# A change to a kernel

A Trainium2 kernel in raw Bass. Each change is traced through the code before it is run; then its result is given, and at the end why.

## The inputs

From the reference program:

~~~python
kernel_name = 'mk_adj_preln_d1_adj_r2_3eb7bd'
_drawn_inputs = setup_inputs
def setup_inputs(seed: int=0):
    np.random.seed(seed)
    _w = jnp.asarray
    def _rec_inputs():
        import jax
        import jax.numpy as jnp
        _gk = jax.random.key(seed)
        x = -0.0002928 + 1 * jax.random.normal(jax.random.fold_in(_gk, 1), (4096, 256), jnp.float32)
        _w = (1.0 + jnp.arange(4096, dtype=jnp.float32)) ** (-0.5)
        _w = _w / _w.mean()
        _pij = jnp.clip(0.000976562 * _w[:, None] * _w[None, :], 0.0, 1.0)
        _a = jax.random.uniform(jax.random.fold_in(_gk, 2), (4096, 4096)) < _pij
        adj = _a.astype(jnp.int32)
        return (x, adj)
    x, adj = _rec_inputs()
    def _L0_gnn_setup():
        import jax, jax.numpy as jnp
        import numpy as np
        N, D_IN, D_OUT = (4096, 256, 256)
        key = jax.random.key(seed)
        ks = jax.random.split(key, 8)
        scale_in = 1.0 / np.sqrt(D_IN)
        scale_cat = 1.0 / np.sqrt(2 * D_OUT)
        return {'x': jax.random.normal(ks[0], (N, D_IN), dtype=jnp.float32), 'adj': jax.random.randint(ks[1], (N, N), 0, 2, dtype=jnp.int32), 'W_self': jax.random.uniform(ks[2], (D_IN, D_OUT), jnp.float32, -scale_in, scale_in), 'b_self': jax.random.uniform(ks[3], (D_OUT,), jnp.float32, -scale_in, scale_in), 'W_nb': jax.random.uniform(ks[4], (D_IN, D_OUT), jnp.float32, -scale_in, scale_in), 'b_nb': jax.random.uniform(ks[5], (D_OUT,), jnp.float32, -scale_in, scale_in), 'W_comb': jax.random.uniform(ks[6], (2 * D_OUT, D_OUT), jnp.float32, -scale_cat, scale_cat), 'b_comb': jax.random.uniform(ks[7], (D_OUT,), jnp.float32, -scale_cat, scale_cat)}
    _L0_gnn_all = _L0_gnn_setup()
    _L0_gnn_in = {k: v for k, v in _L0_gnn_all.items() if k in ('W_self', 'b_self', 'W_nb', 'b_nb', 'W_comb', 'b_comb')}
    del _L0_gnn_all
    return {'x': x, 'adj': adj, 'L0_gnn_W_self': _L0_gnn_in['W_self'], 'L0_gnn_b_self': _L0_gnn_in['b_self'], 'L0_gnn_W_nb': _L0_gnn_in['W_nb'], 'L0_gnn_b_nb': _L0_gnn_in['b_nb'], 'L0_gnn_W_comb': _L0_gnn_in['W_comb'], 'L0_gnn_b_comb': _L0_gnn_in['b_comb']}
def setup_inputs(seed=0):
    import zlib
    import numpy as np
    out = dict(_drawn_inputs(seed))
    spreads = {}
    factors = {'L0_gnn_b_self': 5.977, 'L0_gnn_b_nb': 5.284, 'L0_gnn_b_comb': 3.14}
    for name, (base, spread) in spreads.items():
        noise = np.random.default_rng([zlib.crc32(name.encode()), seed]).standard_normal(out[name].shape)
        drawn = base * np.exp(spread * noise) if base else spread * noise
        out[name] = jnp.asarray(drawn.astype(out[name].dtype))
    for name, factor in factors.items():
        out[name] = (out[name] * factor).astype(out[name].dtype)
    return out
~~~

## The kernel

This version passes the check below. Parts that the changes do not touch are left out, as marked.

~~~python
from contextlib import ExitStack
import concourse.bass as bass
from concourse import mybir
ALU = mybir.AluOpType
ACT = mybir.ActivationFunctionType
F32 = mybir.dt.float32
F16 = mybir.dt.float16
I32 = mybir.dt.int32
P = 128
EPS = 1e-5
LIMIT = 1024.0
H_SCALE = 1024.0
MAGNITUDE = 0x7FFFFFFF
EXPONENT = 0x7F800000
INVERSE = 254 << 23
TINY = 1e-30
STEEP = 32.0
WARM_UP = 12
PAIRS = 16
GROUPS = 8
BLOCKS = 4
UNITS = BLOCKS * GROUPS
COLS = 512
RAWS = 4
RING = 3
A11, A12, A21, A22, S1, S4, S2, S3 = range(8)
T1, T2, T3, T4, B21, B22, B11, B12 = range(8)
P1, P6, P7, P5, P2, P4, P3 = range(7)
PRODUCTS = ((P1, A11, B11), (P6, S2, T2), (P7, S3, T3), (P5, S1, T1), (P2, A12, B21), (P4, A22, T4), (P3, S4, B22))
BOTTOM_FIRST = ((1, 0), (1, 1), (0, 0), (0, 1))
def gnn_kernel(nc, x_nat, x_t, adj_t, w_self_t, w_nb_t, w_comb, b_hidden, b_comb, out):
    D = 256
    KC = D // P
    rd_dram = nc.dram_tensor("rd_dram", (BLOCKS, 2, COLS), F32, kind="Internal").ap()
    with ExitStack() as ctx:
        def sb(name, shape, dt):
            return ctx.enter_context(nc.sbuf_tensor(name, shape, dt))
        def psum(name):
            return ctx.enter_context(nc.psum_tensor(name, [P, COLS], F32))
        def sem(name):
            return ctx.enter_context(nc.semaphore(name))
        xs = sb("xs", [P, GROUPS, 1024], F32)
        ops = sb("ops", [P, 7, PAIRS, 2, P], F16)
        ops_b12 = sb("ops_b12", [P, 2, 2, 2, P], F16)
        raw = sb("raw", [P, RAWS, 4 * COLS], I32)
        mask = sb("mask", [P, RING, 8, 2 * COLS], F16)
        parts = sb("parts", [P, 2, 8, 2, P], F32)
        h_t = sb("h_t", [P, 2, 2, 2, 2, 2, P], F16)
        counts = sb("counts", [P, 2, COLS], F16)
        counts_pair = sb("counts_pair", [P, 2, COLS], F16)
        ws_split = sb("ws_split", [P, 2, KC, D], F16)
        wn = sb("wn", [P, KC, D], F32)
# ... lines 53 to 70 left out
        ones_column = sb("ones_column", [P, 1], F16)
# ... lines 72 to 77 left out
        stage = mask[:, RING - 1, :, :].rearrange("p s n -> p (s n)").bitcast(F32)
# ... lines 79 to 86 left out
        late = parts[:, :, :, :, :].rearrange("p r o s n -> p (r o s n)")
        x_out = late[:, 0:2048].rearrange("p (h e n) -> p h e n", h=2, e=2)
        comb_1 = late[:, 2048:2560]
        comb_2 = late[:, 2560:3072]
        comb_3 = late[:, 3072:3584]
        comb_4 = late[:, 3584:4096]
        chunks = ((comb_1, comb_3), (comb_2, comb_4))
        rdeg_wide = h_t[:, 0].rearrange("p d e s q n -> p (d e s q n)").bitcast(F32).rearrange("p (e n) -> p e n", e=2)
        bank = [psum(f"bank{i}") for i in range(7)]
        misc = psum("misc")
        def nb_bank(b, k):
            return misc if b < BLOCKS - 1 or k == 0 else bank[(P1, P6, P7)[k - 1]]
        ps_wn, ps_ws, ps_colsum, ps_cols = (bank[P7], bank[P5]), (bank[P2], bank[P4]), bank[P3], misc
# ... lines 100 to 104 left out
        ht_landed = [sem(f"ht_landed{i}") for i in range(2)]
        xt_landed = sem("xt_landed")
# ... lines 107 to 116 left out
        wn_ready = sem("wn_ready")
        abs_ready = sem("abs_ready")
        colsum_ready = sem("colsum_ready")
        share_ready = sem("share_ready")
# ... lines 121 to 138 left out
        h_ready = sem("h_ready")
        t1_ready = sem("t1_ready")
        t2_ready = sem("t2_ready")
        t_ready = sem("t_ready")
        high_ready = sem("high_ready")
        low_ready = sem("low_ready")
        converted = sem("converted")
        s1_ready = sem("s1_ready")
        s2_ready = sem("s2_ready")
        s3_ready = sem("s3_ready")
        s4_ready = sem("s4_ready")
        pair_counted = sem("pair_counted")
        counted = sem("counted")
        unit_done = sem("unit_done")
# ... lines 153 to 155 left out
        product_done = [sem(f"product_done{i}") for i in range(6)]
# ... lines 157 to 159 left out
        p1_ready = sem("p1_ready")
        u2_ready = sem("u2_ready")
        u3_ready = sem("u3_ready")
        u4_ready = sem("u4_ready")
        c22_ready = sem("c22_ready")
        c11_ready = sem("c11_ready")
        c21_ready = sem("c21_ready")
        c12_ready = sem("c12_ready")
        scaled_ready = sem("scaled_ready")
# ... lines 169 to 173 left out
        def _(sp):
            def load_x(g):
                sp.dma_start(xs[:, g, :], x_nat[g]).then_inc(x_landed[g], 16)
            def load_raw(step):
                if step >= RAWS:
                    sp.wait_ge(converted, step - RAWS + 1)
                sp.dma_start(raw[:, step % RAWS, :], adj_t[step]).then_inc(raw_landed[step % RAWS], 16)
            wc_dram = w_comb.rearrange("(c p) n -> p c n", p=P)
            load_x(0)
            sp.dma_start(wn_t, w_nb_t.rearrange("(c p) n -> p c n", p=P)).then_inc(wn_landed, 16)
            sp.dma_start(wc[:, KC:2 * KC, :], wc_dram[:, KC:2 * KC, :]).then_inc(wn_landed, 16)
            load_x(1)
            sp.dma_start(ws_t, w_self_t.rearrange("(c p) n -> p c n", p=P)).then_inc(ws_landed, 16)
            sp.dma_start(wc[:, 0:KC, :], wc_dram[:, 0:KC, :]).then_inc(ws_landed, 16)
            sp.dma_start(b_cols[:, :], b_hidden).then_inc(biases_landed, 16)
            sp.dma_start(b_comb_cols[:, :], b_comb).then_inc(biases_landed, 16)
            load_raw(0)
            load_raw(1)
            load_x(2)
            load_raw(2)
            load_x(3)
            load_raw(3)
            for g in range(4, GROUPS):
                load_x(g)
            for step in range(RAWS, 2 * UNITS):
                load_raw(step)
        @block.gpsimd
        def _(pool):
            def normaliser(g):
                pool.wait_ge(moments_ready, g + 1)
                m = moments[:, g]
                nc.gpsimd.tensor_tensor(mean_sum[:], m[:, :, 1], m[:, :, 4], ALU.add)
# ... lines 206 to 237 left out
            nc.gpsimd.memset(first[0:1, :], 1.0).then_inc(first_ready, 1)
            pool.wait_ge(first_ready, 1)
            for g in range(GROUPS):
                normaliser(g)
            pool.wait_ge(low_ready, GROUPS)
            pool.dma_start(x_out, x_t[0]).then_inc(xt_landed, 16)
            for b in range(BLOCKS):
                pool.wait_ge(rdeg_ready, b + 1)
                pool.dma_start(rd_dram[b].rearrange("e (p c) -> p e c", p=P),
                               rdeg[:, :].rearrange("p (e c) -> p e c", e=2)).then_inc(rd_stored, 16)
                if b == 0:
                    pool.wait_ge(self_done, GROUPS - 1)
                pool.wait_ge(rd_stored, 16 * (b + 1))
                pool.dma_start(rdeg_wide, rd_dram[b:b + 1].rearrange("b e n -> b (e n)").broadcast_to([P, 2 * COLS])
                               .rearrange("p (e n) -> p e n", e=2)).then_inc(rd_landed, 16)
                for k, (side, half) in enumerate(BOTTOM_FIRST):
                    pool.wait_ge(out_ready, 4 * b + k + 1)
                    pool.dma_start(out[b][:, half, side, :], x_out[:, half, side, :]).then_inc(stored, 16)
                pool.wait_ge(stored, 64 * (b + 1))
                if b < BLOCKS - 1:
                    pool.dma_start(x_out, x_t[b + 1]).then_inc(xt_landed, 16)
        @block.scalar
        def _(act):
            def normalise(g):
                act.wait_ge(shift_ready, g + 1)
                if g >= 2:
                    act.wait_ge(low_ready, g - 1)
                for s in range(2):
                    for side in range(2):
                        k = 2 * s + side
                        o = B21 if side else B11
                        last = nc.scalar.activation(
                            parts[:, g % 2, o:o + 2, s, :],
                            xs[:, g, k * D:(k + 1) * D].rearrange("p (h n) -> p h n", h=2), ACT.Relu,
                            bias=shift[:, g, k:k + 1], scale=rstd[:, g, k:k + 1])
                last.then_inc(h_ready, 1)
            def take_high(g):
                act.wait_ge(t_ready, g + 1)
                if g >= 2:
                    act.wait_ge(ht_landed[g % 2], 64 * (g // 2))
                nc.scalar.copy(ops[:, :, 2 * g:2 * g + 2, 0, :], parts[:, g % 2, 0:7, :, :])
                nc.scalar.copy(ops_b12[:, g % 2, :, 0, :], parts[:, g % 2, B12, :, :]).then_inc(high_ready, 1)
            def transpose_h(g):
                act.wait_ge(low_ready, g + 1)
                if g >= 2:
                    act.wait_ge(self_done, g - 1)
                for half, side, o in ((0, 0, B11), (1, 0, B12), (0, 1, B21), (1, 1, B22)):
                    source = ops_b12[:, g % 2] if o == B12 else ops[:, o, 2 * g:2 * g + 2, :, :]
                    act.dma_start_transpose(h_t[:, g % 2, half, side].rearrange("p s q n -> p (s q) n"),
                                            source.rearrange("p s q n -> p (s q n)")).then_inc(ht_landed[g % 2], 16)
            def convert(step):
                u, s = step // 2, step % 2
                act.wait_ge(raw_landed[step % RAWS], 16 * (step // RAWS + 1))
                if u >= RING:
                    act.wait_ge(unit_done, u - RING + 1)
                if u == RING - 1:
                    act.wait_ge(ws_ready, 1)
                    act.wait_ge(cols_ready, 2)
                nc.scalar.activation(mask[:, u % RING, A11:A22 + 1, s * COLS:(s + 1) * COLS],
                                     raw[:, step % RAWS, :].rearrange("p (q n) -> p q n", q=4), ACT.Sigmoid,
                                     bias=steep_bias[:], scale=2 * STEEP).then_inc(converted, 1)
            def take_self(g, half):
                act.wait_ge(self_done, g + 1) if half else act.wait_ge(self_half_done, g + 1)
                nc.scalar.activation(xs[:, g, half * COLS:(half + 1) * COLS], misc[:, :], ACT.Identity,
                                     bias=bias[:, half:half + 1], scale=unscale_cols[:, half:half + 1]
                                     ).then_inc(s_ready, 1)
            def take_p1(b):
                act.wait_ge(product_done[P1], b + 1)
                nc.scalar.copy(comb_1, bank[P1][:, :]).then_inc(p1_ready, 1)
            act.wait_ge(steep_ready, 1)
            nc.scalar.activation(unscale_cols[:, 0:1], steep_bias[:], ACT.Sigmoid)
            act.wait_ge(wn_folded, 1)
            for c in range(KC):
                last = nc.scalar.copy(wn[:, c, :], ps_wn[c][:, 0:D])
# ... lines 312 to 330 left out
            for u in range(GROUPS, UNITS):
# ... lines 332 to 334 left out
                if u % GROUPS == 1:
                    take_p1(u // GROUPS - 1)
# ... lines 337 to 341 left out
            take_p1(BLOCKS - 1)
        @block.vector
        def _(dve):
            def take_moments(g):
                dve.wait_ge(x_landed[g], 16)
                for k in range(4):
                    last = nc.vector.bn_stats(moments[:, g, k, :], xs[:, g, k * D:(k + 1) * D])
                last.then_inc(moments_ready, 1)
            def b_side(g):
                f = parts[:, g % 2]
                dve.wait_ge(h_ready, g + 1)
                nc.vector.tensor_tensor(f[:, T1], f[:, B12], f[:, B11], ALU.subtract).then_inc(t1_ready, 1)
                nc.vector.tensor_tensor(f[:, T3], f[:, B22], f[:, B12], ALU.subtract)
                dve.wait_ge(t1_ready, g + 1)
                nc.vector.tensor_tensor(f[:, T2], f[:, B22], f[:, T1], ALU.subtract).then_inc(t2_ready, 1)
                dve.wait_ge(t2_ready, g + 1)
                nc.vector.tensor_tensor(f[:, T4], f[:, B21], f[:, T2], ALU.subtract).then_inc(t_ready, 1)
            def take_low(g):
                dve.wait_ge(high_ready, g + 1)
                t = slice(2 * g, 2 * g + 2)
                nc.vector.tensor_tensor(ops[:, :, t, 1, :], parts[:, g % 2, 0:7, :, :], ops[:, :, t, 0, :], ALU.subtract)
                nc.vector.tensor_tensor(ops_b12[:, g % 2, :, 1, :], parts[:, g % 2, B12, :, :],
                                        ops_b12[:, g % 2, :, 0, :], ALU.subtract).then_inc(low_ready, 1)
            def a_side(u):
                m = mask[:, u % RING]
                dve.wait_ge(converted, 2 * u + 2)
                nc.vector.tensor_tensor(m[:, S1], m[:, A21], m[:, A22], ALU.add).then_inc(s1_ready, 1)
                nc.vector.tensor_tensor(m[:, S3], m[:, A11], m[:, A21], ALU.subtract).then_inc(s3_ready, 1)
                dve.wait_ge(s1_ready, u + 1)
                nc.vector.tensor_tensor(m[:, S2], m[:, S1], m[:, A11], ALU.subtract).then_inc(s2_ready, 1)
                dve.wait_ge(s2_ready, u + 1)
                nc.vector.tensor_tensor(m[:, S4], m[:, A12], m[:, S2], ALU.subtract).then_inc(s4_ready, 1)
                first_of_block = u % GROUPS == 0
                target = counts if first_of_block else counts_pair
                if first_of_block and u > 0:
                    dve.wait_ge(deg_summed, u // GROUPS)
                dve.wait_ge(s4_ready, u + 1)
                nc.vector.tensor_tensor(target[:, :, :], m[:, S1:S4 + 1, 0:COLS], m[:, S1:S4 + 1, COLS:2 * COLS],
                                        ALU.add).then_inc(pair_counted, 1)
                dve.wait_ge(pair_counted, u + 1)
                if not first_of_block:
                    nc.vector.tensor_tensor(counts[:, :, :], counts[:, :, :], counts_pair[:, :, :],
                                            ALU.add).then_inc(counted, 1)
            def degree(b):
                dve.wait_ge(deg_summed, b + 1)
                nc.vector.tensor_scalar(deg[:], misc[:, 0:8], 1.0, H_SCALE, ALU.max, ALU.mult).then_inc(deg_taken, 1)
                dve.wait_ge(deg_taken, b + 1)
                if b > 0:
                    dve.wait_ge(rd_stored, 16 * b)
                nc.vector.reciprocal(rdeg[:], deg[:]).then_inc(rdeg_ready, 1)
            def combine(b):
                def done(i):
                    dve.wait_ge(product_done[i], b + 1)
                dve.wait_ge(p1_ready, b + 1)
                done(P6)
                nc.vector.tensor_tensor(comb_3, bank[P6][:, :], comb_1, ALU.add).then_inc(u2_ready, 1)
                done(P7)
                dve.wait_ge(u2_ready, b + 1)
                nc.vector.tensor_tensor(comb_2, bank[P7][:, :], comb_3, ALU.add).then_inc(u3_ready, 1)
                done(P5)
                dve.wait_ge(u3_ready, b + 1)
                nc.vector.tensor_tensor(comb_4, bank[P5][:, :], comb_2, ALU.add).then_inc(c22_ready, 1)
                nc.vector.tensor_tensor(comb_3, bank[P5][:, :], comb_3, ALU.add).then_inc(u4_ready, 1)
                done(P2)
                nc.vector.tensor_tensor(comb_1, bank[P2][:, :], comb_1, ALU.add).then_inc(c11_ready, 1)
                done(P4)
                dve.wait_ge(c22_ready, b + 1)
                nc.vector.tensor_tensor(comb_2, bank[P4][:, :], comb_2, ALU.add).then_inc(c21_ready, 1)
                dve.wait_ge(unit_done, GROUPS * (b + 1))
                dve.wait_ge(u4_ready, b + 1)
                nc.vector.tensor_tensor(comb_3, bank[P3][:, :], comb_3, ALU.add).then_inc(c12_ready, 1)
            def scale(b):
                dve.wait_ge(rd_landed, 16 * (b + 1))
                dve.wait_ge(c22_ready, b + 1)
                nc.vector.tensor_tensor(comb_4, comb_4, rdeg_wide[:, 1, :], ALU.mult).then_inc(scaled_ready, 1)
                dve.wait_ge(c21_ready, b + 1)
                nc.vector.tensor_tensor(comb_2, comb_2, rdeg_wide[:, 1, :], ALU.mult).then_inc(scaled_ready, 1)
                dve.wait_ge(c11_ready, b + 1)
                nc.vector.tensor_tensor(comb_1, comb_1, rdeg_wide[:, 0, :], ALU.mult).then_inc(scaled_ready, 1)
                dve.wait_ge(c12_ready, b + 1)
                nc.vector.tensor_tensor(comb_3, comb_3, rdeg_wide[:, 0, :], ALU.mult).then_inc(scaled_ready, 1)
            def finish(b, k):
                side, half = BOTTOM_FIRST[k]
                own = xs[:, 2 * b:2 * b + 2, half * COLS + side * D:half * COLS + (side + 1) * D]
                target = x_out[:, half, side, :]
                dve.wait_ge(nb_done, 4 * b + k + 1)
                nc.vector.tensor_tensor(own, nb_bank(b, k)[:, :].rearrange("p (g n) -> p g n", g=2), own,
                                        ALU.add).then_inc(pre_ready, 1)
                dve.wait_ge(xt_landed, 16 * (b + 1))
                dve.wait_ge(pre_ready, 4 * b + k + 1)
                nc.vector.scalar_tensor_tensor(out=target.rearrange("p (g n) -> p g n", g=2), in0=own, scalar=0.0,
                                               in1=target.rearrange("p (g n) -> p g n", g=2),
                                               op0=ALU.max, op1=ALU.add).then_inc(out_ready, 1)
# ... lines 435 to 439 left out
            for c in range(KC):
                last = nc.vector.tensor_scalar(abs_ws[:, c, :].bitcast(I32), ps_ws[c][:, 0:D].bitcast(I32),
                                               MAGNITUDE, None, ALU.bitwise_and)
            last.then_inc(abs_ready, 1)
            b_side(0)
            dve.wait_ge(colsum_ready, 1)
            nc.vector.tensor_scalar(share, ps_colsum[:, 0:D], TINY, 1.0 / LIMIT,
                                    ALU.max, ALU.mult).then_inc(share_ready, 1)
            dve.wait_ge(share_ready, 1)
            nc.vector.tensor_scalar(unscale.bitcast(I32), share.bitcast(I32), EXPONENT, None,
                                    ALU.bitwise_and).then_inc(unscale_ready, 1)
# ... lines 451 to 461 left out
            nc.vector.tensor_scalar(unscale_cols[:, :], ps_cols[:, 2:4], 1.0 / H_SCALE, None,
                                    ALU.mult).then_inc(cols_ready, 1)
            dve.wait_ge(ws_high_ready, 1)
            nc.vector.tensor_tensor(ws_split[:, 1], ws_scaled, ws_split[:, 0], ALU.subtract).then_inc(ws_ready, 1)
            for u in range(GROUPS):
                if u + 1 < GROUPS:
                    b_side(u + 1)
                a_side(u)
# ... lines 470 to 473 left out
            for b in range(BLOCKS):
                if b < BLOCKS - 1:
                    a_side(GROUPS * (b + 1))
                degree(b)
                combine(b)
                if b < BLOCKS - 1:
                    a_side(GROUPS * (b + 1) + 1)
                scale(b)
                for k in range(4):
                    if b < BLOCKS - 1:
                        a_side(GROUPS * (b + 1) + 2 + k)
                    finish(b, k)
                if b < BLOCKS - 1:
                    a_side(GROUPS * (b + 1) + 6)
                    a_side(GROUPS * (b + 1) + 7)
        @block.tensor
        def _(pe):
            def fold(w_t, offset, target, c):
                for m in range(KC):
                    last = nc.tensor.matmul(target[c][:, 0:D], w_t[:, m, c * P:(c + 1) * P], wc[:, offset + m, :],
                                            start=(m == 0), stop=(m == KC - 1))
                return last
            def product(u, i):
                p, slot, o = PRODUCTS[i]
                b, g = u // GROUPS, u % GROUPS
                for s in range(2):
                    t = 2 * g + s
                    for part in range(2):
                        last = nc.tensor.matmul(bank[p][:, :], ops[:, o, t, part, :],
                                                mask[:, u % RING, slot, s * COLS:(s + 1) * COLS],
                                                start=(g == 0 and s == 0 and part == 0),
                                                stop=(g == GROUPS - 1 and s == 1 and part == 1))
                if p == P3:
                    last.then_inc(unit_done, 1)
                elif g == GROUPS - 1:
                    last.then_inc(product_done[p], 1)
            def self_half(g, half):
                for c in range(KC):
                    for part in range(2):
                        for w_part in range(2):
                            last = nc.tensor.matmul(
                                misc[:, :], ws_split[:, w_part, c, half * P:(half + 1) * P],
                                h_t[:, g % 2, c, :, :, part, :].rearrange("p e s n -> p (e s) n"),
                                start=(c == 0 and part == 0 and w_part == 0),
                                stop=(c == KC - 1 and part == 1 and w_part == 1))
                last.then_inc(self_done if half else self_half_done, 1)
            def degrees(b):
                pe.wait_ge(pair_counted, GROUPS * (b + 1))
                pe.wait_ge(counted, (GROUPS - 1) * (b + 1))
                for side in range(2):
                    for c in range(4):
                        target = misc[:, 4 * side + c:4 * side + c + 1]
                        last = nc.tensor.matmul(target, counts[:, 0, c::4], ones_column[:], start=True, stop=(side == 1))
                        if side == 0:
                            last = nc.tensor.matmul(target, counts[:, 1, c::4], ones_column[:], start=False, stop=True)
                last.then_inc(deg_summed, 1)
            def neighbours(b, k):
                side, half = BOTTOM_FIRST[k]
                for c in range(KC):
                    last = nc.tensor.matmul(nb_bank(b, k)[:, :], wn[:, c, half * P:(half + 1) * P], chunks[side][c],
                                            start=(c == 0), stop=(c == KC - 1))
                last.then_inc(nb_done, 1)
            pe.wait_ge(ones_ready, 1)
            for _ in range(WARM_UP):
# ... lines 538 to 557 left out
            for half in range(2):
                last = nc.tensor.matmul(ps_cols[:, 2 + half:3 + half], unscale[:, half * P:(half + 1) * P], first[:],
                                        start=True, stop=True)
            last.then_inc(cols_summed, 1)
            pe.wait_ge(column_ready, 1)
            for u in range(UNITS):
                b, g = u // GROUPS, u % GROUPS
                def begin(i, taken):
                    if b > 0 and g == 0:
                        pe.wait_ge(taken, b)
                    product(u, i)
                pe.wait_ge(converted, 2 * u + 2)
                if b == 0:
                    pe.wait_ge(low_ready, g + 1)
                begin(0, p1_ready)
                pe.wait_ge(s2_ready, u + 1)
                begin(1, u2_ready)
                if 1 <= u <= GROUPS:
                    pe.wait_ge(ht_landed[(u - 1) % 2], 64 * ((u - 1) // 2 + 1))
                    if u == 1:
                        pe.wait_ge(ws_ready, 1)
# ... lines 579 to 584 left out
                if u == 0:
                    pe.wait_ge(wn_ready, 1)
                pe.wait_ge(s3_ready, u + 1)
                begin(2, u3_ready)
                if b > 0 and 2 <= g <= 5:
                    k = g - 2
                    if k == 0:
                        pe.wait_ge(scaled_ready, 4 * b - 2)
                        if b == 1:
                            pe.wait_ge(s_ready, 2 * GROUPS)
# ... lines 595 to 598 left out
                    if k == 2:
                        pe.wait_ge(scaled_ready, 4 * b)
                    neighbours(b - 1, k)
                pe.wait_ge(s1_ready, u + 1)
                begin(3, u4_ready)
                if u == 0:
                    pe.wait_ge(ws_scaled_ready, 1)
                begin(4, c11_ready)
# ... lines 607 to 609 left out
                begin(5, c21_ready)
                pe.wait_ge(s4_ready, u + 1)
                if u == 0:
                    pe.wait_ge(share_ready, 1)
# ... lines 614 to 619 left out
                if b > 0 and g == 0:
                    pe.wait_ge(c12_ready, b)
                product(u, 6)
            for k in range(4):
                pe.wait_ge(scaled_ready, 4 * BLOCKS - (2 if k < 2 else 0))
                neighbours(BLOCKS - 1, k)
def kernel(x, adj, L0_gnn_W_self, L0_gnn_b_self, L0_gnn_W_nb, L0_gnn_b_nb, L0_gnn_W_comb, L0_gnn_b_comb):
# ... lines 627 to 630 left out
    N, D = x.shape
    KC = D // P
    x_nat = x.reshape(2, GROUPS, 2, P, D).transpose(1, 3, 2, 0, 4).reshape(GROUPS, P, 4 * D)
    x_t = x.reshape(2, BLOCKS, COLS, KC, P).transpose(1, 4, 3, 0, 2)
# ... lines 635 to 648 left out
    ins = [nc.dram_tensor(name, a.shape, mybir.dt.from_np(a.dtype), kind="ExternalInput").ap()
           for name, a in arrays.items()]
    out = nc.dram_tensor("out", (BLOCKS, P, KC, 2, COLS), F32, kind="ExternalOutput").ap()
# ... lines 652 to 655 left out
~~~

## The check

Each version is built for the chip and then run in the instruction-level simulator with its race detector on. The run must end, and the outputs must be finite and agree with the reference within bounds. A version can fail by a data race, a semaphore race, a deadlock, NaN or inf, wrong values, a read of memory that it has not written, or a refusal by the build. The simulator fills memory that was never written with NaN and refuses most reads of bytes that still belong to an earlier tile. The race detector takes semaphore waits and drains, with what follows from them, as order. Queue order serves between TensorE's matmuls and transposes, except in the row-tile case below; on another engine it does not order a compute instruction's write after an earlier compute instruction's read, whatever the distance. It also counts as data races, when nothing orders them, two engines on one PSUM bank and 32-partition quadrant, reads included; two matmuls from different row tiles of one tiling mode into one bank and quadrant; and two Pool instructions in which different Q7 cores both read or both write the same 16 partitions, the cores being counted from each operand's start partition. A wait on an engine's compute instruction covers its earlier compute instructions. Most reads of SBUF or PSUM bytes last written under another tensor's name are refused, padding included.

## Change 1, to the kernel above

~~~diff
--- before.py
+++ after.py
@@ -21,13 +21,11 @@
 BLOCKS = 4
 UNITS = BLOCKS * GROUPS
 COLS = 512
-RAWS = 4
-RING = 3
-A11, A12, A21, A22, S1, S4, S2, S3 = range(8)
-T1, T2, T3, T4, B21, B22, B11, B12 = range(8)
-P1, P6, P7, P5, P2, P4, P3 = range(7)
-PRODUCTS = ((P1, A11, B11), (P6, S2, T2), (P7, S3, T3), (P5, S1, T1), (P2, A12, B21), (P4, A22, T4), (P3, S4, B22))
-BOTTOM_FIRST = ((1, 0), (1, 1), (0, 0), (0, 1))
+RAWS = 6
+RING = 4
+A11, A12, A21, A22 = range(4)
+QUARTERS = ((1, 0), (1, 1), (0, 0), (0, 1))
+BANKS = 7
 def gnn_kernel(nc, x_nat, x_t, adj_t, w_self_t, w_nb_t, w_comb, b_hidden, b_comb, out):
     D = 256
     KC = D // P
@@ -40,12 +38,14 @@
         def sem(name):
             return ctx.enter_context(nc.semaphore(name))
         xs = sb("xs", [P, GROUPS, 1024], F32)
-        ops = sb("ops", [P, 7, PAIRS, 2, P], F16)
-        ops_b12 = sb("ops_b12", [P, 2, 2, 2, P], F16)
+        ops = sb("ops", [P, 2, 2, PAIRS, 2, P], F16)
         raw = sb("raw", [P, RAWS, 4 * COLS], I32)
-        mask = sb("mask", [P, RING, 8, 2 * COLS], F16)
-        parts = sb("parts", [P, 2, 8, 2, P], F32)
+        mask = sb("mask", [P, RING, 4, 2 * COLS], F16)
+        parts = sb("parts", [P, 2, 2, 2, 2, P], F32)
+        x_out = sb("x_out", [P, 2, 2, COLS], F32)
+        scaled = sb("scaled", [P, 4, COLS], F32)
         h_t = sb("h_t", [P, 2, 2, 2, 2, 2, P], F16)
+        sides = sb("sides", [P, 2, 2 * COLS], F16)
         counts = sb("counts", [P, 2, COLS], F16)
         counts_pair = sb("counts_pair", [P, 2, COLS], F16)
         ws_split = sb("ws_split", [P, 2, KC, D], F16)
@@ -75,7 +75,7 @@
         unscale_cols = sb("unscale_cols", [P, KC], F32)
         deg = sb("deg", [P, 8], F32)
         rdeg = sb("rdeg", [P, 8], F32)
-        stage = mask[:, RING - 1, :, :].rearrange("p s n -> p (s n)").bitcast(F32)
+        stage = mask[:, 1:RING, :, :].rearrange("p r s n -> p (r s n)").bitcast(F32)
         ws_t = stage[:, 0:512].rearrange("p (c n) -> p c n", c=KC)
         wn_t = stage[:, 512:1024].rearrange("p (c n) -> p c n", c=KC)
         wc = stage[:, 1024:2048].rearrange("p (c n) -> p c n", c=2 * KC)
@@ -84,19 +84,14 @@
         share = stage[:, 3072:3328]
         unscale = stage[:, 3328:3584]
         rescale = stage[:, 3584:3840]
-        late = parts[:, :, :, :, :].rearrange("p r o s n -> p (r o s n)")
-        x_out = late[:, 0:2048].rearrange("p (h e n) -> p h e n", h=2, e=2)
-        comb_1 = late[:, 2048:2560]
-        comb_2 = late[:, 2560:3072]
-        comb_3 = late[:, 3072:3584]
-        comb_4 = late[:, 3584:4096]
-        chunks = ((comb_1, comb_3), (comb_2, comb_4))
         rdeg_wide = h_t[:, 0].rearrange("p d e s q n -> p (d e s q n)").bitcast(F32).rearrange("p (e n) -> p e n", e=2)
-        bank = [psum(f"bank{i}") for i in range(7)]
+        bank = [psum(f"bank{i}") for i in range(BANKS)]
         misc = psum("misc")
+        def sum_bank(b, k):
+            return bank[(4 * b + k) % BANKS]
         def nb_bank(b, k):
-            return misc if b < BLOCKS - 1 or k == 0 else bank[(P1, P6, P7)[k - 1]]
-        ps_wn, ps_ws, ps_colsum, ps_cols = (bank[P7], bank[P5]), (bank[P2], bank[P4]), bank[P3], misc
+            return misc if b < BLOCKS - 1 or k == 0 else bank[k + 1]
+        ps_wn, ps_ws, ps_colsum, ps_cols = (bank[2], bank[3]), (bank[4], bank[5]), bank[6], misc
         x_landed = [sem(f"x_landed{g}") for g in range(GROUPS)]
         wn_landed = sem("wn_landed")
         ws_landed = sem("ws_landed")
@@ -137,34 +132,20 @@
         rstd_ready = sem("rstd_ready")
         shift_ready = sem("shift_ready")
         h_ready = sem("h_ready")
-        t1_ready = sem("t1_ready")
-        t2_ready = sem("t2_ready")
-        t_ready = sem("t_ready")
         high_ready = sem("high_ready")
         low_ready = sem("low_ready")
         converted = sem("converted")
-        s1_ready = sem("s1_ready")
-        s2_ready = sem("s2_ready")
-        s3_ready = sem("s3_ready")
-        s4_ready = sem("s4_ready")
+        sides_counted = sem("sides_counted")
         pair_counted = sem("pair_counted")
         counted = sem("counted")
         unit_done = sem("unit_done")
         self_done = sem("self_done")
         self_half_done = sem("self_half_done")
         s_ready = sem("s_ready")
-        product_done = [sem(f"product_done{i}") for i in range(6)]
+        block_done = [sem(f"block_done{i}") for i in range(3)]
         deg_summed = sem("deg_summed")
         deg_taken = sem("deg_taken")
         rdeg_ready = sem("rdeg_ready")
-        p1_ready = sem("p1_ready")
-        u2_ready = sem("u2_ready")
-        u3_ready = sem("u3_ready")
-        u4_ready = sem("u4_ready")
-        c22_ready = sem("c22_ready")
-        c11_ready = sem("c11_ready")
-        c21_ready = sem("c21_ready")
-        c12_ready = sem("c12_ready")
         scaled_ready = sem("scaled_ready")
         nb_done = sem("nb_done")
         pre_ready = sem("pre_ready")
@@ -195,7 +176,7 @@
             load_raw(3)
             for g in range(4, GROUPS):
                 load_x(g)
-            for step in range(RAWS, 2 * UNITS):
+            for step in range(4, 2 * UNITS):
                 load_raw(step)
         @block.gpsimd
         def _(pool):
@@ -240,7 +221,7 @@
             for g in range(GROUPS):
                 normaliser(g)
             pool.wait_ge(low_ready, GROUPS)
-            pool.dma_start(x_out, x_t[0]).then_inc(xt_landed, 16)
+            pool.dma_start(x_out[:, :, :, :], x_t[0]).then_inc(xt_landed, 16)
             for b in range(BLOCKS):
                 pool.wait_ge(rdeg_ready, b + 1)
                 pool.dma_start(rd_dram[b].rearrange("e (p c) -> p e c", p=P),
@@ -250,12 +231,12 @@
                 pool.wait_ge(rd_stored, 16 * (b + 1))
                 pool.dma_start(rdeg_wide, rd_dram[b:b + 1].rearrange("b e n -> b (e n)").broadcast_to([P, 2 * COLS])
                                .rearrange("p (e n) -> p e n", e=2)).then_inc(rd_landed, 16)
-                for k, (side, half) in enumerate(BOTTOM_FIRST):
+                for k, (side, half) in enumerate(QUARTERS):
                     pool.wait_ge(out_ready, 4 * b + k + 1)
                     pool.dma_start(out[b][:, half, side, :], x_out[:, half, side, :]).then_inc(stored, 16)
                 pool.wait_ge(stored, 64 * (b + 1))
                 if b < BLOCKS - 1:
-                    pool.dma_start(x_out, x_t[b + 1]).then_inc(xt_landed, 16)
+                    pool.dma_start(x_out[:, :, :, :], x_t[b + 1]).then_inc(xt_landed, 16)
         @block.scalar
         def _(act):
             def normalise(g):
@@ -265,32 +246,32 @@
                 for s in range(2):
                     for side in range(2):
                         k = 2 * s + side
-                        o = B21 if side else B11
                         last = nc.scalar.activation(
-                            parts[:, g % 2, o:o + 2, s, :],
+                            parts[:, g % 2, side, :, s, :],
                             xs[:, g, k * D:(k + 1) * D].rearrange("p (h n) -> p h n", h=2), ACT.Relu,
                             bias=shift[:, g, k:k + 1], scale=rstd[:, g, k:k + 1])
                 last.then_inc(h_ready, 1)
             def take_high(g):
-                act.wait_ge(t_ready, g + 1)
-                if g >= 2:
-                    act.wait_ge(ht_landed[g % 2], 64 * (g // 2))
-                nc.scalar.copy(ops[:, :, 2 * g:2 * g + 2, 0, :], parts[:, g % 2, 0:7, :, :])
-                nc.scalar.copy(ops_b12[:, g % 2, :, 0, :], parts[:, g % 2, B12, :, :]).then_inc(high_ready, 1)
+                act.wait_ge(h_ready, g + 1)
+                for side in range(2):
+                    last = nc.scalar.copy(ops[:, side, :, 2 * g:2 * g + 2, 0, :], parts[:, g % 2, side])
+                last.then_inc(high_ready, 1)
             def transpose_h(g):
                 act.wait_ge(low_ready, g + 1)
                 if g >= 2:
                     act.wait_ge(self_done, g - 1)
-                for half, side, o in ((0, 0, B11), (1, 0, B12), (0, 1, B21), (1, 1, B22)):
-                    source = ops_b12[:, g % 2] if o == B12 else ops[:, o, 2 * g:2 * g + 2, :, :]
-                    act.dma_start_transpose(h_t[:, g % 2, half, side].rearrange("p s q n -> p (s q) n"),
-                                            source.rearrange("p s q n -> p (s q n)")).then_inc(ht_landed[g % 2], 16)
+                for side in range(2):
+                    for half in range(2):
+                        act.dma_start_transpose(h_t[:, g % 2, half, side].rearrange("p s q n -> p (s q) n"),
+                                                ops[:, side, half, 2 * g:2 * g + 2].rearrange("p s q n -> p (s q n)")
+                                                ).then_inc(ht_landed[g % 2], 16)
             def convert(step):
                 u, s = step // 2, step % 2
                 act.wait_ge(raw_landed[step % RAWS], 16 * (step // RAWS + 1))
                 if u >= RING:
                     act.wait_ge(unit_done, u - RING + 1)
-                if u == RING - 1:
+                    act.wait_ge(sides_counted, u - RING + 1)
+                if u == 1:
                     act.wait_ge(ws_ready, 1)
                     act.wait_ge(cols_ready, 2)
                 nc.scalar.activation(mask[:, u % RING, A11:A22 + 1, s * COLS:(s + 1) * COLS],
@@ -301,9 +282,6 @@
                 nc.scalar.activation(xs[:, g, half * COLS:(half + 1) * COLS], misc[:, :], ACT.Identity,
                                      bias=bias[:, half:half + 1], scale=unscale_cols[:, half:half + 1]
                                      ).then_inc(s_ready, 1)
-            def take_p1(b):
-                act.wait_ge(product_done[P1], b + 1)
-                nc.scalar.copy(comb_1, bank[P1][:, :]).then_inc(p1_ready, 1)
             act.wait_ge(steep_ready, 1)
             nc.scalar.activation(unscale_cols[:, 0:1], steep_bias[:], ACT.Sigmoid)
             act.wait_ge(wn_folded, 1)
@@ -332,14 +310,11 @@
                 convert(2 * u)
                 if u == GROUPS:
                     take_self(u - 2, 0)
-                if u % GROUPS == 1:
-                    take_p1(u // GROUPS - 1)
                 if u == GROUPS + 1:
                     take_self(u - 2, 0)
                 convert(2 * u + 1)
                 if u < GROUPS + 2:
                     take_self(u - 2, 1)
-            take_p1(BLOCKS - 1)
         @block.vector
         def _(dve):
             def take_moments(g):
@@ -347,36 +322,23 @@
                 for k in range(4):
                     last = nc.vector.bn_stats(moments[:, g, k, :], xs[:, g, k * D:(k + 1) * D])
                 last.then_inc(moments_ready, 1)
-            def b_side(g):
-                f = parts[:, g % 2]
-                dve.wait_ge(h_ready, g + 1)
-                nc.vector.tensor_tensor(f[:, T1], f[:, B12], f[:, B11], ALU.subtract).then_inc(t1_ready, 1)
-                nc.vector.tensor_tensor(f[:, T3], f[:, B22], f[:, B12], ALU.subtract)
-                dve.wait_ge(t1_ready, g + 1)
-                nc.vector.tensor_tensor(f[:, T2], f[:, B22], f[:, T1], ALU.subtract).then_inc(t2_ready, 1)
-                dve.wait_ge(t2_ready, g + 1)
-                nc.vector.tensor_tensor(f[:, T4], f[:, B21], f[:, T2], ALU.subtract).then_inc(t_ready, 1)
             def take_low(g):
                 dve.wait_ge(high_ready, g + 1)
-                t = slice(2 * g, 2 * g + 2)
-                nc.vector.tensor_tensor(ops[:, :, t, 1, :], parts[:, g % 2, 0:7, :, :], ops[:, :, t, 0, :], ALU.subtract)
-                nc.vector.tensor_tensor(ops_b12[:, g % 2, :, 1, :], parts[:, g % 2, B12, :, :],
-                                        ops_b12[:, g % 2, :, 0, :], ALU.subtract).then_inc(low_ready, 1)
-            def a_side(u):
-                m = mask[:, u % RING]
+                for side in range(2):
+                    target = ops[:, side, :, 2 * g:2 * g + 2, :, :]
+                    last = nc.vector.tensor_tensor(target[:, :, :, 1, :], parts[:, g % 2, side], target[:, :, :, 0, :],
+                                                   ALU.subtract)
+                last.then_inc(low_ready, 1)
+            def count(u):
+                m = mask[:, u % RING].rearrange("p (e q) n -> p e q n", e=2)
                 dve.wait_ge(converted, 2 * u + 2)
-                nc.vector.tensor_tensor(m[:, S1], m[:, A21], m[:, A22], ALU.add).then_inc(s1_ready, 1)
-                nc.vector.tensor_tensor(m[:, S3], m[:, A11], m[:, A21], ALU.subtract).then_inc(s3_ready, 1)
-                dve.wait_ge(s1_ready, u + 1)
-                nc.vector.tensor_tensor(m[:, S2], m[:, S1], m[:, A11], ALU.subtract).then_inc(s2_ready, 1)
-                dve.wait_ge(s2_ready, u + 1)
-                nc.vector.tensor_tensor(m[:, S4], m[:, A12], m[:, S2], ALU.subtract).then_inc(s4_ready, 1)
+                nc.vector.tensor_tensor(sides[:, :, :], m[:, :, 0, :], m[:, :, 1, :], ALU.add).then_inc(sides_counted, 1)
                 first_of_block = u % GROUPS == 0
                 target = counts if first_of_block else counts_pair
                 if first_of_block and u > 0:
                     dve.wait_ge(deg_summed, u // GROUPS)
-                dve.wait_ge(s4_ready, u + 1)
-                nc.vector.tensor_tensor(target[:, :, :], m[:, S1:S4 + 1, 0:COLS], m[:, S1:S4 + 1, COLS:2 * COLS],
+                dve.wait_ge(sides_counted, u + 1)
+                nc.vector.tensor_tensor(target[:, :, :], sides[:, :, 0:COLS], sides[:, :, COLS:2 * COLS],
                                         ALU.add).then_inc(pair_counted, 1)
                 dve.wait_ge(pair_counted, u + 1)
                 if not first_of_block:
@@ -389,39 +351,17 @@
                 if b > 0:
                     dve.wait_ge(rd_stored, 16 * b)
                 nc.vector.reciprocal(rdeg[:], deg[:]).then_inc(rdeg_ready, 1)
-            def combine(b):
-                def done(i):
-                    dve.wait_ge(product_done[i], b + 1)
-                dve.wait_ge(p1_ready, b + 1)
-                done(P6)
-                nc.vector.tensor_tensor(comb_3, bank[P6][:, :], comb_1, ALU.add).then_inc(u2_ready, 1)
-                done(P7)
-                dve.wait_ge(u2_ready, b + 1)
-                nc.vector.tensor_tensor(comb_2, bank[P7][:, :], comb_3, ALU.add).then_inc(u3_ready, 1)
-                done(P5)
-                dve.wait_ge(u3_ready, b + 1)
-                nc.vector.tensor_tensor(comb_4, bank[P5][:, :], comb_2, ALU.add).then_inc(c22_ready, 1)
-                nc.vector.tensor_tensor(comb_3, bank[P5][:, :], comb_3, ALU.add).then_inc(u4_ready, 1)
-                done(P2)
-                nc.vector.tensor_tensor(comb_1, bank[P2][:, :], comb_1, ALU.add).then_inc(c11_ready, 1)
-                done(P4)
-                dve.wait_ge(c22_ready, b + 1)
-                nc.vector.tensor_tensor(comb_2, bank[P4][:, :], comb_2, ALU.add).then_inc(c21_ready, 1)
-                dve.wait_ge(unit_done, GROUPS * (b + 1))
-                dve.wait_ge(u4_ready, b + 1)
-                nc.vector.tensor_tensor(comb_3, bank[P3][:, :], comb_3, ALU.add).then_inc(c12_ready, 1)
             def scale(b):
                 dve.wait_ge(rd_landed, 16 * (b + 1))
-                dve.wait_ge(c22_ready, b + 1)
-                nc.vector.tensor_tensor(comb_4, comb_4, rdeg_wide[:, 1, :], ALU.mult).then_inc(scaled_ready, 1)
-                dve.wait_ge(c21_ready, b + 1)
-                nc.vector.tensor_tensor(comb_2, comb_2, rdeg_wide[:, 1, :], ALU.mult).then_inc(scaled_ready, 1)
-                dve.wait_ge(c11_ready, b + 1)
-                nc.vector.tensor_tensor(comb_1, comb_1, rdeg_wide[:, 0, :], ALU.mult).then_inc(scaled_ready, 1)
-                dve.wait_ge(c12_ready, b + 1)
-                nc.vector.tensor_tensor(comb_3, comb_3, rdeg_wide[:, 0, :], ALU.mult).then_inc(scaled_ready, 1)
+                for k, (side, half) in enumerate(QUARTERS):
+                    if k < 3:
+                        dve.wait_ge(block_done[k], b + 1)
+                    else:
+                        dve.wait_ge(unit_done, GROUPS * (b + 1))
+                    nc.vector.tensor_tensor(scaled[:, k, :], sum_bank(b, k)[:, :], rdeg_wide[:, side, :],
+                                            ALU.mult).then_inc(scaled_ready, 1)
             def finish(b, k):
-                side, half = BOTTOM_FIRST[k]
+                side, half = QUARTERS[k]
                 own = xs[:, 2 * b:2 * b + 2, half * COLS + side * D:half * COLS + (side + 1) * D]
                 target = x_out[:, half, side, :]
                 dve.wait_ge(nb_done, 4 * b + k + 1)
@@ -441,7 +381,6 @@
                 last = nc.vector.tensor_scalar(abs_ws[:, c, :].bitcast(I32), ps_ws[c][:, 0:D].bitcast(I32),
                                                MAGNITUDE, None, ALU.bitwise_and)
             last.then_inc(abs_ready, 1)
-            b_side(0)
             dve.wait_ge(colsum_ready, 1)
             nc.vector.tensor_scalar(share, ps_colsum[:, 0:D], TINY, 1.0 / LIMIT,
                                     ALU.max, ALU.mult).then_inc(share_ready, 1)
@@ -464,28 +403,24 @@
             dve.wait_ge(ws_high_ready, 1)
             nc.vector.tensor_tensor(ws_split[:, 1], ws_scaled, ws_split[:, 0], ALU.subtract).then_inc(ws_ready, 1)
             for u in range(GROUPS):
-                if u + 1 < GROUPS:
-                    b_side(u + 1)
-                a_side(u)
+                count(u)
                 if u + 1 < GROUPS:
                     take_low(u + 1)
                 if u + 3 < GROUPS:
                     take_moments(u + 3)
             for b in range(BLOCKS):
+                degree(b)
+                scale(b)
                 if b < BLOCKS - 1:
-                    a_side(GROUPS * (b + 1))
-                degree(b)
-                combine(b)
-                if b < BLOCKS - 1:
-                    a_side(GROUPS * (b + 1) + 1)
-                scale(b)
+                    count(GROUPS * (b + 1))
+                    count(GROUPS * (b + 1) + 1)
                 for k in range(4):
                     if b < BLOCKS - 1:
-                        a_side(GROUPS * (b + 1) + 2 + k)
+                        count(GROUPS * (b + 1) + 2 + k)
                     finish(b, k)
                 if b < BLOCKS - 1:
-                    a_side(GROUPS * (b + 1) + 6)
-                    a_side(GROUPS * (b + 1) + 7)
+                    count(GROUPS * (b + 1) + 6)
+                    count(GROUPS * (b + 1) + 7)
         @block.tensor
         def _(pe):
             def fold(w_t, offset, target, c):
@@ -493,20 +428,26 @@
                     last = nc.tensor.matmul(target[c][:, 0:D], w_t[:, m, c * P:(c + 1) * P], wc[:, offset + m, :],
                                             start=(m == 0), stop=(m == KC - 1))
                 return last
-            def product(u, i):
-                p, slot, o = PRODUCTS[i]
+            def product(u, k):
+                side, half = QUARTERS[k]
                 b, g = u // GROUPS, u % GROUPS
+                if k == 0:
+                    pe.wait_ge(converted, 2 * u + 2)
+                    if b == 0:
+                        pe.wait_ge(low_ready, g + 1)
+                if g == 0 and 4 * b + k >= BANKS:
+                    pe.wait_ge(scaled_ready, 4 * b + k - BANKS + 1)
                 for s in range(2):
-                    t = 2 * g + s
-                    for part in range(2):
-                        last = nc.tensor.matmul(bank[p][:, :], ops[:, o, t, part, :],
-                                                mask[:, u % RING, slot, s * COLS:(s + 1) * COLS],
-                                                start=(g == 0 and s == 0 and part == 0),
-                                                stop=(g == GROUPS - 1 and s == 1 and part == 1))
-                if p == P3:
+                    for j in range(2):
+                        for part in range(2):
+                            last = nc.tensor.matmul(sum_bank(b, k)[:, :], ops[:, j, half, 2 * g + s, part, :],
+                                                    mask[:, u % RING, 2 * side + j, s * COLS:(s + 1) * COLS],
+                                                    start=(g == 0 and s == 0 and j == 0 and part == 0),
+                                                    stop=(g == GROUPS - 1 and s == 1 and j == 1 and part == 1))
+                if k == 3:
                     last.then_inc(unit_done, 1)
                 elif g == GROUPS - 1:
-                    last.then_inc(product_done[p], 1)
+                    last.then_inc(block_done[k], 1)
             def self_half(g, half):
                 for c in range(KC):
                     for part in range(2):
@@ -523,14 +464,12 @@
                 for side in range(2):
                     for c in range(4):
                         target = misc[:, 4 * side + c:4 * side + c + 1]
-                        last = nc.tensor.matmul(target, counts[:, 0, c::4], ones_column[:], start=True, stop=(side == 1))
-                        if side == 0:
-                            last = nc.tensor.matmul(target, counts[:, 1, c::4], ones_column[:], start=False, stop=True)
+                        last = nc.tensor.matmul(target, counts[:, side, c::4], ones_column[:], start=True, stop=True)
                 last.then_inc(deg_summed, 1)
             def neighbours(b, k):
-                side, half = BOTTOM_FIRST[k]
+                side, half = QUARTERS[k]
                 for c in range(KC):
-                    last = nc.tensor.matmul(nb_bank(b, k)[:, :], wn[:, c, half * P:(half + 1) * P], chunks[side][c],
+                    last = nc.tensor.matmul(nb_bank(b, k)[:, :], wn[:, c, half * P:(half + 1) * P], scaled[:, (0 if side else 2) + c, :],
                                             start=(c == 0), stop=(c == KC - 1))
                 last.then_inc(nb_done, 1)
             pe.wait_ge(ones_ready, 1)
@@ -562,16 +501,7 @@
             pe.wait_ge(column_ready, 1)
             for u in range(UNITS):
                 b, g = u // GROUPS, u % GROUPS
-                def begin(i, taken):
-                    if b > 0 and g == 0:
-                        pe.wait_ge(taken, b)
-                    product(u, i)
-                pe.wait_ge(converted, 2 * u + 2)
-                if b == 0:
-                    pe.wait_ge(low_ready, g + 1)
-                begin(0, p1_ready)
-                pe.wait_ge(s2_ready, u + 1)
-                begin(1, u2_ready)
+                product(u, 0)
                 if 1 <= u <= GROUPS:
                     pe.wait_ge(ht_landed[(u - 1) % 2], 64 * ((u - 1) // 2 + 1))
                     if u == 1:
@@ -582,10 +512,7 @@
                     if u == GROUPS:
                         pe.wait_ge(deg_taken, 1)
                     self_half(u - 1, 0)
-                if u == 0:
-                    pe.wait_ge(wn_ready, 1)
-                pe.wait_ge(s3_ready, u + 1)
-                begin(2, u3_ready)
+                product(u, 1)
                 if b > 0 and 2 <= g <= 5:
                     k = g - 2
                     if k == 0:
@@ -599,27 +526,22 @@
                     if k == 2:
                         pe.wait_ge(scaled_ready, 4 * b)
                     neighbours(b - 1, k)
-                pe.wait_ge(s1_ready, u + 1)
-                begin(3, u4_ready)
                 if u == 0:
+                    pe.wait_ge(wn_ready, 1)
                     pe.wait_ge(ws_scaled_ready, 1)
-                begin(4, c11_ready)
+                product(u, 2)
                 if 1 <= u <= GROUPS:
                     pe.wait_ge(s_ready, 2 * u - 1)
                     self_half(u - 1, 1)
-                begin(5, c21_ready)
-                pe.wait_ge(s4_ready, u + 1)
-                if u == 0:
-                    pe.wait_ge(share_ready, 1)
                 if g == GROUPS - 1:
                     if b == 0:
                         pe.wait_ge(s_ready, 2 * u)
                     else:
                         pe.wait_ge(pre_ready, 4 * b)
                     degrees(b)
-                if b > 0 and g == 0:
-                    pe.wait_ge(c12_ready, b)
-                product(u, 6)
+                if u == 0:
+                    pe.wait_ge(share_ready, 1)
+                product(u, 3)
             for k in range(4):
                 pe.wait_ge(scaled_ready, 4 * BLOCKS - (2 if k < 2 else 0))
                 neighbours(BLOCKS - 1, k)
~~~

### Trace

1. Hunks in order.
- Constants: RAWS 4→6, RING 3→4; product tables become `QUARTERS` and `BANKS`.
- Buffers: `ops` 6-D, `ops_b12` dropped, `mask` 4 planes, `parts` smaller; `x_out`, `scaled`, `sides` new.
- `stage` spans mask slots 1..3; `late`/`comb_*` gone; `sum_bank`, `nb_bank`, `ps_*` numbered.
- Semaphores: Strassen ones removed; `sides_counted`, `block_done` added.
- SP: last raw loop starts at step 4. Pool: `x_out` whole, `QUARTERS`.
- ACT: normalise, take_high, transpose_h, convert, no take_p1.
- DVE: b_side, combine gone; a_side becomes count; scale reads PSUM; block order changed.
- PE: product, degrees, neighbours, loop order.

2. Space. The old changed buffers take 57344+2048+32768+49152+16384 = 157696 bytes per partition. The new ones take ops 32768, raw 49152, mask 32768, parts 8192, x_out 8192, scaled 8192, sides 4096, together 143360. It shrinks. PSUM stays at 7+1 banks.

3. Stage. Slots 1..3 hold 12288 fp16, or 6144 fp32. The old stage had 4096 fp32, so every old offset lies in slots 1 and 2. Does a convert overwrite it early? Slot 0 holds u=0. At u=1, `act.wait_ge(ws_ready, 1)` and `act.wait_ge(cols_ready, 2)` precede the write, the same pair that formerly guarded the single stage slot, and u=2 and u=3 follow on ACT. Could that wait deadlock? `ws_ready` needs `ws_high_ready` from ACT, whose place is in left-out lines. DVE raises `ws_ready` before count(0), and no printed line of that prefix needs converted step 2. What is printed gives no cycle; the unseen ACT order remains a residual.

4. Raw ring. Steps 4 and 5 satisfy `step >= RAWS` false and fill slots 4 and 5. Step 6 waits converted ≥1, and convert(0) has then consumed slot 0 and its count of 16. Step 16 waits converted ≥11. The `raw_landed` list is left out; its length cannot be read here.

5. B operands. normalise(g) writes `parts[:, g % 2, side, :, s, :]` shape [P,2,128]; take_high reads [P,2,2,128] into `ops[:, side, :, 2g:2g+2, 0, :]` of the same shape. take_low's `parts[:, g % 2, side]` minus part 0 of its target goes to part 1, same shape. take_high waits `h_ready`, take_low waits `high_ready`, and normalise(g≥2) waits low_ready g-1, which is take_low(g-2), the last reader of that slot. The removed `ht_landed` wait protected reuse of `ops_b12`; ops now has a separate pair per g. Transposes wait low_ready and, for slot reuse in h_t, self_done g-1. All of them still issue from ACT, a single transposing stream.

6. Count. `sides` is written, then `dve.wait_ge(sides_counted, u + 1)` precedes its read. Is the next write of `sides` ordered after that read? `dve.wait_ge(pair_counted, u + 1)` ends every unit's second step, so yes. Is counts_pair rewritten before the add of the previous unit has read it? The `counted` add of u-1 has no wait of its own, but the sides op of u follows it on DVE, and the wait on sides_counted u+1 covers earlier instructions. The s1, s2 and s4 waits removed on DVE are replaced by that one. At u=8 counts is overwritten after deg_summed 1. Values: sides ≤2, pair ≤4, eight units ≤32, exact in fp16.

7. Mask reuse. convert at u=4 waits unit_done 1 and sides_counted 1; at u=12, 9 and 9; at u=31, 28 and 28. The readers are PE matmuls, with unit_done on the last product of the unit, and the sides op. Both are covered. The pair op reads only `sides`.

8. Algebra. `mask[..., 2 * side + j]` is A(side+1, j+1); `ops[:, j, half]` is B(j+1, half+1). The sum over j gives A11·B11+A12·B21 for side 0, half 0. Only g=0,s=0,j=0,part=0 starts. Degrees: the view groups planes (0,1) and (2,3), so counts[:,0]=A11+A12 and counts[:,1]=A21+A22. The old S1+S4 equals A11+A12, in agreement. Every degree column is now one matmul with start and stop, and no group is left open in misc.

9. Sum banks. Block 0 uses 0,1,2,3; block 1 uses 4,5,6,0; block 2 uses 1,2,3,4; block 3 uses 5,6,0,1. Product(8,3) rewrites bank 0 and waits scaled_ready 1; product(16,0) on bank 1 waits 2; product(24,3), index 15, on bank 1 waits 9, which is index 8, also bank 1. Setup banks: 2,3 carry ps_wn, and `wn_ready` precedes product(0,2); 4,5 and 6 wait ws_scaled_ready and share_ready at u=0, before u=8. Final neighbours use misc, 2, 3, 4, whose block 2 sums are indices 9,10,11, all covered by scaled_ready 14.

10. Scaled. scaled[k] for k=0,1 is side 1 and k=2,3 side 0; neighbours take `(0 if side else 2) + c`. With k=0, PE waits 4b-2, i.e. two of block b-1; k=2 waits all four. Does scale(b+1) overwrite while PE reads? finish(b,3) waited nb_done 4b+4 earlier on DVE. Each multiply has one PSUM input and one SBUF input, legal for VectorE. rdeg_wide is reloaded after rdeg_ready b+1, which follows scale(b-1) on DVE.

11. misc. Degrees(0) waits s_ready 14 and self_half(7,0) waits deg_taken 1. First neighbours wait s_ready 16; degrees(b) waits pre_ready 4b. Last, neighbours(3,0) follow scaled_ready 14, after degree(3). Waits between k=1..3 are partly left out. No new overlap is seen.

12. Deadlock around block ends. DVE now runs degree(0), scale(0) before count(8). degree(0) needs deg_summed 1, raised in u=7 before product(7,3); this needs count(7) and s_ready 14. ACT reaches take_self(6,0) after convert(16), which needs unit_done 5 and sides_counted 5. scale(0) needs rd_landed (Pool: self_done 7, raised in u=7) and unit_done 8, with nothing from u=8. PE at product(8,3) waits scaled_ready 1. self_half(7,1) waits s_ready 15, from ACT after convert(18), which needs unit_done 6. No cycle.
Mid block: finish(0,0) follows count(10), and convert(21) needs 7. PE u=12 needs finish(0,1) after count(11), whose mask slot needs 8 and 8. u=15 waits pre_ready 4, finish(0,3), placed after count(13). degree(1) follows count(15). At the end, block 3 runs without counts and PE issues neighbours(3,k) once scaled_ready reaches 14 and 16. It runs through.

13. x_out as its own tensor: written by DMA, then `xt_landed` before finish, `out_ready` before the store, and `stored` 64(b+1) before reload. No alias with parts remains.

14. Weighing. No fault was found in printed lines. The riskiest new access is the in-rotation rewrite of a sum bank while DVE may read it, closed by `pe.wait_ge(scaled_ready, 4 * b + k - BANKS + 1)`; next is the stage overwrite at u=1, closed by `ws_ready` and `cols_ready`. Residual risk lies in the unseen ACT order and unseen names. A pass is expected.

Verdict before the run: it passes the check (chance of passing: 88 in 100).

### Result

The version passed the check. It also gave the right result on a Trainium2 chip.

## Why change 1 passed

A near version failed with a data race:

~~~text
RaceCondition: Single-core race (core 0)
WRITE(mask) without proper synchronization with prior op READ(mask) which is DVE instruction #90, but this WRITE is only synchronized with DVE instructions through #86.
Prior Instruction I-1002 : DVE TensorTensor wait:S[converted]>=18 out=[dt.float16@sides_set:[[2048, 128], [1, 2048]]] in=[dt.float16@mask_set:[[16384, 128], [2048, 2], [1, 1024]], dt.float16@mask_set+1024:[[16384, 128], [2048, 2], [1, 1024]]] op=AluOpType.add  update:S[sides_counted]++1
[cut]
~~~

From that version to this one:

~~~diff
--- before.py
+++ after.py
@@ -271,4 +271,5 @@
                 if u >= RING:
                     act.wait_ge(unit_done, u - RING + 1)
+                    act.wait_ge(sides_counted, u - RING + 1)
                 if u == 1:
                     act.wait_ge(ws_ready, 1)
~~~

The easiest place to break is reuse of a `mask` slot. `convert` overwrites A11 to A22 while two engines read them: PE in `product` and DVE in `count`. Before the change `unit_done` covered both, because PE waited for `s4_ready` before the P3 product that raises it. The last DVE reads of the A planes were therefore already done. The pair sum read only S1 and S4, which `convert` does not write.

Change 1 removes those PE waits. Apart from `converted`, the operands and a free bank, the products wait for nothing from `count`, so `unit_done` no longer vouches for the count of the same unit, except in the last unit of a block, where `degrees` waits for `pair_counted` before the last product. The line `act.wait_ge(sides_counted, u - RING + 1)` puts that order back. The later pair sum reads only `sides`, so this semaphore covers every DVE read of the slot.

The near version lacks exactly this line. Its message names the DVE add that waits `converted`>=18, which is unit 8 (2 × 8 + 2), in slot 0. The write is likely the convert of u=12, the next user of slot 0; the message does not print it. It was ordered only through DVE #86, while the read is #90. With the line, u=12 waits for `sides_counted` 9, which is unit 8's own increment. The message gives the race; the rule that another engine's read must be ordered before the overwrite is the check's.

The trace in hindsight. The forecast was right. Step 7 decided it: it took u=4, u=12 and u=31 to 1, 9 and 28 for both semaphores, and noted that the pair sum reads only `sides`. Those values recount correctly. Step 14 ranked the sum banks and the stage overwrite as riskiest and did not name this slot, though step 7 had closed it. Step 3 left the ACT order open, and steps 4, 11 and 12 touched left-out lines: the `raw_landed` list, the waits between the k=1 to 3 neighbours, and PE's need for finish(0,1) at u=12. The simulator pass settles these doubts for the check; the separate chip run gave the right result.

To carry over. When a change removes waits through which one engine's completion semaphore also vouched for another engine's reads, list every reader of each reused ring slot and find, for each, a wait by the overwriting engine that covers it.
